# Double-buffering the discarded elementwise output of the row-max reduction in a hand-synchronised attention and FFN block

A Trainium2 kernel in raw Bass, reviewed for correctness before it was run.

## The reference

~~~python
import numpy as np
import jax
import jax.numpy as jnp
def _softmax(x, axis=-1):
    return jax.nn.softmax(x, axis=axis)
def _gelu(x):
    return jax.nn.gelu(x, approximate=True)
def _silu(x):
    return jax.nn.silu(x)
def _sigmoid(x):
    return jax.nn.sigmoid(x)
def _layernorm(x, axis=-1, eps=1e-05):
    m = jnp.mean(x, axis=axis, keepdims=True)
    v = jnp.var(x, axis=axis, keepdims=True)
    return (x - m) / jnp.sqrt(v + eps)
def _scatter_add(tgt, idx, src, axis=0):
    return tgt.at[idx].add(src)
def _segment_sum(src, seg, n):
    return jax.ops.segment_sum(src, seg, n)
kernel_name = 'mk_seq_postln_d1_jaxref_r4_b56138'
def setup_inputs(seed: int=0):
    np.random.seed(seed)
    _w = jnp.asarray
    def _L0_attn_setup():
        import jax, jax.numpy as jnp
        import numpy as np
        import math
        D_MODEL = 512
        NUM_HEADS = 16
        HEAD_DIM = D_MODEL // NUM_HEADS
        key = jax.random.key(seed)
        k_x, k_wqkv, k_bqkv, k_wo, k_bo = jax.random.split(key, 5)
        B, S = (2, 512)
        scale = 1.0 / math.sqrt(D_MODEL)
        return {'x': jax.random.normal(k_x, (B, S, D_MODEL), dtype=jnp.float32), 'w_qkv': jax.random.normal(k_wqkv, (3 * D_MODEL, D_MODEL), dtype=jnp.float32) * scale, 'b_qkv': jax.random.normal(k_bqkv, (3 * D_MODEL,), dtype=jnp.float32) * 0.01, 'w_out': jax.random.normal(k_wo, (D_MODEL, D_MODEL), dtype=jnp.float32) * scale, 'b_out': jax.random.normal(k_bo, (D_MODEL,), dtype=jnp.float32) * 0.01}
    _L0_attn_in = _L0_attn_setup()
    def _L0_ffn_setup():
        import jax, jax.numpy as jnp
        import numpy as np
        ZERO_POINT = 128.0
        def _dequant(wq, scale):
            return (wq.astype(jnp.float32) - ZERO_POINT) * scale[:, None]
        key = jax.random.key(seed)
        ks = jax.random.split(key, 7)
        H, I = (512, 2048)
        B, S = (2, 512)
        hidden_state = jax.random.normal(ks[0], (B, S, H), dtype=jnp.float32)
        gate_w = jax.random.randint(ks[1], (I, H), 0, 64, dtype=jnp.int32)
        up_w = jax.random.randint(ks[2], (I, H), 0, 64, dtype=jnp.int32)
        down_w = jax.random.randint(ks[3], (H, I), 0, 64, dtype=jnp.int32)
        gate_scale = jax.random.uniform(ks[4], (I,), dtype=jnp.float32) * 0.02
        up_scale = jax.random.uniform(ks[5], (I,), dtype=jnp.float32) * 0.02
        down_scale = jax.random.uniform(ks[6], (H,), dtype=jnp.float32) * 0.02
        return {'hidden_state': hidden_state, 'gate_w': gate_w, 'gate_scale': gate_scale, 'up_w': up_w, 'up_scale': up_scale, 'down_w': down_w, 'down_scale': down_scale}
    _L0_ffn_in = _L0_ffn_setup()
    _d = {'L0_attn_x': _L0_attn_in['x'], 'L0_attn_w_qkv': _L0_attn_in['w_qkv'], 'L0_attn_b_qkv': _L0_attn_in['b_qkv'], 'L0_attn_w_out': _L0_attn_in['w_out'], 'L0_attn_b_out': _L0_attn_in['b_out'], 'L0_ffn_gate_w': _L0_ffn_in['gate_w'], 'L0_ffn_gate_scale': _L0_ffn_in['gate_scale'], 'L0_ffn_up_w': _L0_ffn_in['up_w'], 'L0_ffn_up_scale': _L0_ffn_in['up_scale'], 'L0_ffn_down_w': _L0_ffn_in['down_w'], 'L0_ffn_down_scale': _L0_ffn_in['down_scale']}
    _x0 = _d['L0_attn_x']
    _d['L0_attn_x'] = jax.random.normal(jax.random.fold_in(jax.random.key(seed), 1), (4, 512, 512), dtype=_x0.dtype)
    del _x0
    return _d
def reference(L0_attn_x, L0_attn_w_qkv, L0_attn_b_qkv, L0_attn_w_out, L0_attn_b_out, L0_ffn_gate_w, L0_ffn_gate_scale, L0_ffn_up_w, L0_ffn_up_scale, L0_ffn_down_w, L0_ffn_down_scale):
    def _L0_attn_ref(x, w_qkv, b_qkv, w_out, b_out):
        import jax, jax.numpy as jnp
        import numpy as np
        import math
        D_MODEL = 512
        NUM_HEADS = 16
        HEAD_DIM = D_MODEL // NUM_HEADS
        B, S, D = x.shape
        H, Hd = (NUM_HEADS, HEAD_DIM)
        qkv = jnp.einsum('bsd,ed->bse', x, w_qkv) + b_qkv
        qkv = qkv.reshape(B, S, 3, H, Hd)
        q = jnp.transpose(qkv[:, :, 0], (0, 2, 1, 3))
        k = jnp.transpose(qkv[:, :, 1], (0, 2, 1, 3))
        v = jnp.transpose(qkv[:, :, 2], (0, 2, 1, 3))
        scores = jnp.einsum('bhqd,bhkd->bhqk', q, k) / math.sqrt(Hd)
        causal = jnp.triu(jnp.full((S, S), -jnp.inf, dtype=scores.dtype), k=1)
        scores = scores + causal[None, None]
        attn = jax.nn.softmax(scores, axis=-1)
        out = jnp.einsum('bhqk,bhkd->bhqd', attn, v)
        out = jnp.transpose(out, (0, 2, 1, 3)).reshape(B, S, D)
        return jnp.einsum('bsd,ed->bse', out, w_out) + b_out
    def _L0_ffn_ref(hidden_state, gate_w, gate_scale, up_w, up_scale, down_w, down_scale):
        import jax, jax.numpy as jnp
        import numpy as np
        ZERO_POINT = 128.0
        def _dequant(wq, scale):
            return (wq.astype(jnp.float32) - ZERO_POINT) * scale[:, None]
        Wg = _dequant(gate_w, gate_scale)
        Wu = _dequant(up_w, up_scale)
        Wd = _dequant(down_w, down_scale)
        g = jnp.einsum('bsh,ih->bsi', hidden_state, Wg)
        u = jnp.einsum('bsh,ih->bsi', hidden_state, Wu)
        h = jax.nn.silu(g) * u
        return jnp.einsum('bsi,hi->bsh', h, Wd)
    x = L0_attn_x
    x = _layernorm(x + _L0_attn_ref(x, L0_attn_w_qkv, L0_attn_b_qkv, L0_attn_w_out, L0_attn_b_out), axis=-1)
    x = _layernorm(x + _L0_ffn_ref(x, L0_ffn_gate_w, L0_ffn_gate_scale, L0_ffn_up_w, L0_ffn_up_scale, L0_ffn_down_w, L0_ffn_down_scale), axis=-1)
    return x
_drawn_inputs = setup_inputs
def setup_inputs(seed=0):
    import zlib
    import numpy as np
    out = dict(_drawn_inputs(seed))
    spreads = {}
    factors = {}
    for name, (base, spread) in spreads.items():
        noise = np.random.default_rng([zlib.crc32(name.encode()), seed]).standard_normal(out[name].shape)
        drawn = base * np.exp(spread * noise) if base else spread * noise
        out[name] = jnp.asarray(drawn.astype(out[name].dtype))
    for name, factor in factors.items():
        out[name] = (out[name] * factor).astype(out[name].dtype)
    return out
~~~

## The kernel before

This version failed with a data race:

~~~text
RaceCondition: Single-core race (core 0)
WRITE(masked) without proper synchronization with prior op WRITE(masked) which is DVE instruction #33, but this WRITE is only synchronized with DVE instructions through #30.
Prior Instruction I-1182 : DVE TENSOR_TENSOR_REDUCE_ADD_MAX wait:S[score_full]>=R[DVE_tmp_1178] out=[dt.float32@masked_set:[[512, 128], [1, 128]], dt.float32@row_max_set:[[16, 128], [1, 1]]] in=[dt.float32@bank2_set:[[512, 128], [1, 128]], dt.float32@causal_set+384:[[512, 128], [1, 128]], -300000000000000000000000000000000000000, 1] isa_opcode=174 verify=True op_name=TENSOR_TENSOR_REDUCE_ADD_MAX rd1_en=True subdim=0 shape=CustomDveShape.TTSS imm2=0.0 row=1 perf_max=0 stateful=False 
Current Instruction I-1187 : DVE TENSOR_TENSOR_REDUCE_ADD_MAX wait:S[score_full]>=R[DVE_tmp_1183] out=[dt.float32@masked_set:[[512, 128], [1, 256]], dt.float32@row_max_set+4:[[16, 128], [1, 1]]] in=[dt.float32@bank3_set:[[512, 128], [1, 256]], dt.float32@causal_set+256:[[512, 128], [1, 256]], -300000000000000000000000000000000000000, 1] isa_opcode=174 verify=True op_name=TENSOR_TENSOR_REDUCE_ADD_MAX rd1_en=True subdim=0 shape=CustomDveShape.TTSS imm2=0.0 row=1 perf_max=0 stateful=False 
~~~

~~~python
import concourse.bass as bass
from concourse import mybir
from contextlib import ExitStack
def postln_block_kernel(nc: bass.Bass, x, w_qkv, b_qkv, w_out, b_out, gate_w, gate_scale, up_w, up_scale,
                        down_w, down_scale, out):
    F32, F32R, I32 = mybir.dt.float32, mybir.dt.float32r, mybir.dt.int32
    ALU, ACT = mybir.AluOpType, mybir.ActivationFunctionType
    P = 128
    B, S, D = x.shape
    HD = 32
    H = D // HD
    I = gate_w.shape[0]
    ND = D // P
    NT = S // P
    NI = I // P
    HG = P // HD
    NG = H // HG
    NE = 3 * D
    SLOTS = HG * NT
    SCALE = float(HD) ** -0.5
    EPS = 1e-5
    ZERO_POINT = 128.0
    FLOOR = -3.0e38
    NW = (NE + D) // P
    TPR = 4
    NROUND = NW // TPR
    STAT = 3 * HD
    JOB_V = ND + 2
    JOB_M = ND + 2 + NT + 2
    JOB_O = JOB_M + 3 * (NG - 2) + 2
    def job_qk(g, n):
        return (ND, JOB_V + NT, *range(JOB_M + 1, JOB_O, 3))[g] + n
    def job_max(g):
        return JOB_M + min(3 * g, 3 * (NG - 2) + 1)
    y1_dram = nc.dram_tensor("y1_scratch", (B * S, D), F32, kind="Internal").ap()
    x_v = x.rearrange("b (t p) d -> b p t d", p=P)
    y1_v = y1_dram.rearrange("(b t p) d -> b p t d", p=P, t=NT)
    out_v = out.rearrange("b (t p) d -> b p t d", p=P)
    gate_v = gate_w.rearrange("(r s p) d -> r p s d", p=P, s=TPR)
    up_v = up_w.rearrange("(r s p) d -> r p s d", p=P, s=TPR)
    down_v = down_w.rearrange("(t p) (s c) -> t p s c", p=P, c=D)
    ctx = ExitStack()
    with ctx:
        def sb(name, shape, dt=F32, where=ctx):
            return where.enter_context(nc.sbuf_tensor(name, shape, dt))
        def sem(name):
            return ctx.enter_context(nc.semaphore(name))
        ident = sb("ident", [P, P])
        x_tok = sb("x_tok", [P, NT, D])
        xT_hi = sb("xT_hi", [P, ND, S], F32R)
        xT_lo = sb("xT_lo", [P, ND, S], F32R)
        z_tok = sb("z_tok", [P, 2, D])
        ln_stat = sb("ln_stat", [P, 6])
        ln_mv = sb("ln_mv", [P, 2])
        ln_var = sb("ln_var", [P, 1])
        ln_rstd = sb("ln_rstd", [P, 1])
        half_power = sb("half_power", [P, 1])
        att = ExitStack()
        wT_hi = sb("wT_hi", [P, ND, NE + D], F32R, att)
        wT_lo = sb("wT_lo", [P, ND, NE + D], F32R, att)
        q_stack = [sb(f"q_stack{i}", [P, HG, S], F32R, att) for i in range(2)]
        k_stack = [sb(f"k_stack{i}", [P, HG, S], F32R, att) for i in range(2)]
        q_hi = sb("q_hi", [P, S], F32R, att)
        q_lo = sb("q_lo", [P, S], F32R, att)
        k_hi = sb("k_hi", [P, S], F32R, att)
        k_lo = sb("k_lo", [P, S], F32R, att)
        v_tok = sb("v_tok", [P, NT, D], F32, att)
        probs = sb("probs", [P, NT, HG, S], F32, att)
        w_stage = probs
        attT_hi = sb("attT_hi", [P, NG, S], F32R, att)
        attT_lo = sb("attT_lo", [P, NG, S], F32R, att)
        attT = sb("attT", [P, S], F32, att)
        inv_sum = sb("inv_sum", [P, S], F32, att)
        masked = sb("masked", [P, S], F32, att)
        causal = sb("causal", [P, S], F32, att)
        ones = sb("ones", [P, HD], F32, att)
        row_max = sb("row_max", [P, NT, HG], F32, att)
        neg_max = sb("neg_max", [P, NT, HG, 2], F32R, att)
        max_rows = sb("max_rows", [2 * HG, S], F32R, att)
        bias_qk = sb("bias_qk", [P, 2 * NG], F32, att)
        bias_v = sb("bias_v", [P, D], F32, att)
        bias_o = sb("bias_o", [P, D], F32, att)
        att.close()
        ffn = ExitStack()
        gateT = sb("gateT", [P, ND, I], F32R, ffn)
        upT = sb("upT", [P, ND, I], F32R, ffn)
        downT = sb("downT", [P, NI, D], F32R, ffn)
        w_int = sb("w_int", [P, 2, TPR, D], I32, ffn)
        w_shift = sb("w_shift", [P, 2, D], F32, ffn)
        silu = sb("silu", [P, 2, S], F32, ffn)
        hid = sb("hid", [P, S], F32, ffn)
        hid_hi = sb("hid_hi", [P, 2, S], F32R, ffn)
        hid_lo = sb("hid_lo", [P, 2, S], F32R, ffn)
        g_scale = sb("g_scale", [P, NI], F32, ffn)
        u_scale = sb("u_scale", [P, NI], F32, ffn)
        d_scale = sb("d_scale", [P, D], F32, ffn)
        ffn.close()
        bank = [ctx.enter_context(nc.psum_tensor(f"bank{i}", [P, 512], F32)) for i in range(8)]
        pj, score, scoreT, pv_acc, sum_acc = bank[0:2], bank[2:4], bank[4:6], bank[6], bank[7]
        gate_acc, up_acc, down_acc = bank[0:2], bank[2:4], bank[4:8]
        consts_ready = sem("consts_ready")
        pool_step = sem("pool_step")
        bias_loaded = sem("bias_loaded")
        w_loaded = [sem(f"w_loaded{r}") for r in range(NROUND)]
        w_full = sem("w_full")
        w_hi_done = sem("w_hi_done")
        w_free = sem("w_free")
        x_loaded = sem("x_loaded")
        xT_full = sem("xT_full")
        xT_hi_done = sem("xT_hi_done")
        xT_done = sem("xT_done")
        xb_done = sem("xb_done")
        v_full = sem("v_full")
        v_done = sem("v_done")
        qk_full = sem("qk_full")
        qk_hi_done = sem("qk_hi_done")
        qk_lo_done = sem("qk_lo_done")
        stacked = sem("stacked")
        stacks_set = sem("stacks_set")
        score_full = sem("score_full")
        max_done = sem("max_done")
        max_hi_done = sem("max_hi_done")
        max_split = sem("max_split")
        maxT_full = sem("maxT_full")
        max_rows_done = sem("max_rows_done")
        max_placed = sem("max_placed")
        scoreT_full = sem("scoreT_full")
        exp_done = sem("exp_done")
        probs_masked = sem("probs_masked")
        pv_full = sem("pv_full")
        inv_done = sem("inv_done")
        att_done = sem("att_done")
        att_hi_done = sem("att_hi_done")
        att_ready = sem("att_ready")
        o_full = sem("o_full")
        z_done = sem("z_done")
        stat_done = sem("stat_done")
        mv_done = sem("mv_done")
        var_done = sem("var_done")
        rstd_done = sem("rstd_done")
        y1_done = sem("y1_done")
        y1_stored = [sem(f"y1_stored{i}") for i in range(2)]
        scales_loaded = sem("scales_loaded")
        fw_loaded = [sem(f"fw_loaded{i}") for i in range(2)]
        fw_shifted = sem("fw_shifted")
        fw_full = sem("fw_full")
        fw_free = sem("fw_free")
        y_loaded = sem("y_loaded")
        yT_full = sem("yT_full")
        yT_hi_done = sem("yT_hi_done")
        yT_done = sem("yT_done")
        gate_full = sem("gate_full")
        up_full = sem("up_full")
        silu_done = sem("silu_done")
        hid_done = sem("hid_done")
        hid_hi_done = sem("hid_hi_done")
        hid_ready = sem("hid_ready")
        down_full = sem("down_full")
        d_done = sem("d_done")
        z2_done = sem("z2_done")
        stat2_done = sem("stat2_done")
        mv2_done = sem("mv2_done")
        var2_done = sem("var2_done")
        rstd2_done = sem("rstd2_done")
        out_done = sem("out_done")
        out_stored = [sem(f"out_stored{i}") for i in range(2)]
        NFW = 2 * NI + ND * NI // TPR
        FW_ROUNDS = NFW // TPR
        block = ctx.enter_context(nc.Block())
        def wait_alone(eng, sem, value):
            value = eng.to_reg(value)
            eng.wait_ge(consts_ready, 1)
            eng.wait_ge(sem, value)
        def ffn_weight_place(n):
            if n < NI:
                return gateT[:, :, n * P:(n + 1) * P]
            if n < 2 * NI:
                return upT[:, :, (n - NI) * P:(n - NI + 1) * P]
            t, s = divmod(n - 2 * NI, TPR)
            return downT[:, TPR * s:TPR * (s + 1), t * P:(t + 1) * P]
        def evict_ffn_weight(eng, n, copy):
            eng.wait_ge(fw_full, n + 1)
            copy(ffn_weight_place(n), pj[n % 2][:, :].rearrange("p (c e) -> p c e", c=TPR)).then_inc(fw_free, 1)
        def shift_ffn_weight(dve, n):
            r, s = divmod(n, TPR)
            dve.wait_ge(fw_loaded[r % 2], 16 * (r // 2 + 1))
            if n >= 2:
                dve.wait_ge(fw_full, n - 1)
            nc.vector.tensor_scalar(w_shift[:, n % 2, :], w_int[:, r % 2, s, :], -ZERO_POINT, None,
                                    ALU.add).then_inc(fw_shifted, 1)
        def residual(dve, b, t):
            dve.wait_ge(o_full, b * NT + t + 1)
            dve.wait_ge(xb_done, b * NT + t + 1)
            dve.wait_ge(y1_stored[t % 2], b * (NT // 2 * 16) + t // 2 * 16)
            nc.vector.tensor_tensor(z_tok[:, t % 2, :], pj[t % 2][:, :], x_tok[:, t, :], ALU.add).then_inc(z_done, 1)
            dve.wait_ge(z_done, b * NT + t + 1)
        def down_sum(dve, b, t):
            dve.wait_ge(down_full, (b + 1) * NI)
            dve.wait_ge(out_stored[t % 2], b * (NT // 2 * 16) + t // 2 * 16)
            nc.vector.tensor_tensor(z_tok[:, t % 2, :], down_acc[t][:, :], d_scale[:, :], ALU.mult).then_inc(d_done, 1)
            dve.wait_ge(d_done, b * NT + t + 1)
            nc.vector.tensor_tensor(z_tok[:, t % 2, :], z_tok[:, t % 2, :], x_tok[:, t, :], ALU.add).then_inc(z2_done, 1)
            dve.wait_ge(z2_done, b * NT + t + 1)
        def layer_norm(dve, b, make_sum, stat, mv, var, rstd, done):
            for t in range(NT):
                make_sum(t)
                z = z_tok[:, t % 2, :]
                nc.vector.bn_stats(ln_stat[:, :], z).then_inc(stat, 1)
                wait_alone(dve, stat, b * NT + t + 1)
                nc.vector.bn_aggr(ln_mv[:, :], ln_stat[:, :]).then_inc(mv, 1)
                dve.wait_ge(mv, b * NT + t + 1)
                nc.vector.tensor_scalar(ln_var[:, :], ln_mv[:, 1:2], EPS, None, ALU.add).then_inc(var, 1)
                dve.wait_ge(rstd, b * NT + t + 1)
                nc.vector.tensor_scalar(z, z, ln_mv[:, 0:1], ln_rstd[:, 0:1], ALU.subtract, ALU.mult).then_inc(done, 1)
        def split_product(acc, a_hi, a_lo, b_hi, b_lo, first, last):
            nc.tensor.matmul(acc, a_hi, b_hi, start=first, stop=False)
            nc.tensor.matmul(acc, a_hi, b_lo, start=False, stop=False)
            return nc.tensor.matmul(acc, a_lo, b_hi, start=False, stop=last)
        @block.sync
        def _(sp):
            with nc.allow_non_contiguous_dma(reason="a bias per partition"):
                sp.dma_start(bias_qk[:, :], b_qkv[0:2 * D].rearrange("(c p) -> p c", p=P)).then_inc(bias_loaded, 16)
            sp.dma_start(bias_v[:, :], b_qkv[2 * D:3 * D].partition_broadcast(P)).then_inc(bias_loaded, 16)
            sp.dma_start(bias_o[:, :], b_out.partition_broadcast(P)).then_inc(bias_loaded, 16)
            for r in range(NROUND):
                src = w_qkv[r * TPR * P:(r + 1) * TPR * P, :] if r < NE // (TPR * P) else w_out
                sp.dma_start(w_stage[:, r, :, :], src.rearrange("(s p) d -> p s d", p=P)).then_inc(w_loaded[r], 16)
            with sp.Fori(0, B) as b:
                wait_alone(sp, z_done, b * NT)
                sp.dma_start(x_tok[:, :, :], x_v[bass.ds(b, 1)].rearrange("o p t d -> (o p) t d")).then_inc(x_loaded, 16)
                def stack(g):
                    wait_alone(sp, qk_lo_done, b * 2 * NG + 2 * (g + 1))
                    if g >= 2:
                        sp.wait_ge(scoreT_full, b * NG * SLOTS + (g - 1) * SLOTS)
                    for j in range(HG):
                        rows = slice(HD * j, HD * (j + 1))
                        for n, (qs, ks) in enumerate(((q_hi, k_hi), (q_hi, k_lo), (q_lo, k_hi))):
                            to = slice(HD * n, HD * (n + 1))
                            sp.dma_start(q_stack[g % 2][to, j, :].bitcast(F32),
                                         qs[rows, :].bitcast(F32)).then_inc(stacked, 16)
                            sp.dma_start(k_stack[g % 2][to, j, :].bitcast(F32),
                                         ks[rows, :].bitcast(F32)).then_inc(stacked, 16)
                def place_max(g):
                    sp.wait_ge(max_rows_done, b * NG + g + 1)
                    for j in range(HG):
                        sp.dma_start(q_stack[g % 2][STAT:STAT + 2, j, :].bitcast(F32),
                                     max_rows[2 * j:2 * j + 2, :].bitcast(F32)).then_inc(max_placed, 16)
                stack(0)
                stack(1)
                place_max(0)
                for g in range(NG):
                    if g + 1 < NG:
                        place_max(g + 1)
                    if g + 2 < NG:
                        stack(g + 2)
                for t in range(NT):
                    wait_alone(sp, y1_done, b * NT + t + 1)
                    sp.dma_start(y1_v[bass.ds(b, 1), :, t, :].rearrange("o p d -> (o p) d"),
                                 z_tok[:, t % 2, :]).then_inc(y1_stored[t % 2], 16)
            for i in range(2):
                sp.wait_ge(y1_stored[i], 16 * B * NT // 2)
            with nc.allow_non_contiguous_dma(reason="a scale per partition"):
                sp.dma_start(g_scale[:, :], gate_scale.rearrange("(c p) -> p c", p=P)).then_inc(scales_loaded, 16)
                sp.dma_start(u_scale[:, :], up_scale.rearrange("(c p) -> p c", p=P)).then_inc(scales_loaded, 16)
            sp.dma_start(d_scale[:, :], down_scale.partition_broadcast(P)).then_inc(scales_loaded, 16)
            for r in range(FW_ROUNDS):
                if r >= 2:
                    sp.wait_ge(fw_shifted, (r - 1) * TPR)
                if r < NI // TPR:
                    src = gate_v[r]
                elif r < 2 * NI // TPR:
                    src = up_v[r - NI // TPR]
                else:
                    src = down_v[r - 2 * NI // TPR]
                sp.dma_start(w_int[:, r % 2, :, :], src).then_inc(fw_loaded[r % 2], 16)
            with sp.Fori(0, B) as b:
                wait_alone(sp, z2_done, b * NT)
                sp.dma_start(x_tok[:, :, :], y1_v[bass.ds(b, 1)].rearrange("o p t d -> (o p) t d")).then_inc(y_loaded, 16)
                for t in range(NT):
                    wait_alone(sp, out_done, b * NT + t + 1)
                    sp.dma_start(out_v[bass.ds(b, 1), :, t, :].rearrange("o p d -> (o p) d"),
                                 z_tok[:, t % 2, :]).then_inc(out_stored[t % 2], 16)
            for i in range(2):
                sp.wait_ge(out_stored[i], 16 * B * NT // 2)
        @block.gpsimd
        def _(pool):
            nc.gpsimd.memset(ident[:, :], 0.0)
            nc.gpsimd.memset(causal[:, :], 0.0)
            nc.gpsimd.memset(ones[:, :], 1.0)
            nc.gpsimd.memset(half_power[:, :], -0.5).then_inc(pool_step, 1)
            pool.wait_ge(pool_step, 1)
            nc.gpsimd.affine_select(out=ident[:, :], in_=ident[:, :], compare_op=ALU.not_equal, fill=1.0, base=0,
                                    pattern=[[-1, P]], channel_multiplier=1)
            nc.gpsimd.affine_select(out=causal[:, S - P:S], in_=causal[:, S - P:S], compare_op=ALU.is_ge, fill=FLOOR,
                                    base=0, pattern=[[-1, P]], channel_multiplier=1).then_inc(consts_ready, 1)
            with pool.Fori(0, B) as b:
                pool.wait_ge(bias_loaded, 48)
                pool.wait_ge(xT_full, (b + 1) * ND)
                for t in range(NT):
                    nc.gpsimd.tensor_tensor(x_tok[:, t, :], x_tok[:, t, :], bias_o[:, :], ALU.add).then_inc(xb_done, 1)
                for g in range(NG):
                    for kb in range(NT):
                        wait_alone(pool, exp_done, b * NG * SLOTS + g * SLOTS + HG * (kb + 1))
                        tri = probs[:, kb, :, kb * P:(kb + 1) * P]
                        nc.gpsimd.affine_select(out=tri, in_=tri, compare_op=ALU.is_ge, fill=0.0, base=0,
                                                pattern=[[0, HG], [1, P]],
                                                channel_multiplier=-1).then_inc(probs_masked, 1)
                for t in range(NT):
                    pool.wait_ge(var_done, b * NT + t + 1)
                    nc.gpsimd.tensor_tensor(ln_rstd[:, :], ln_var[:, :], half_power[:, :], ALU.pow).then_inc(rstd_done, 1)
            with pool.Fori(0, B) as b:
                for t in range(NT):
                    pool.wait_ge(var2_done, b * NT + t + 1)
                    nc.gpsimd.tensor_tensor(ln_rstd[:, :], ln_var[:, :], half_power[:, :], ALU.pow).then_inc(rstd2_done, 1)
        @block.scalar
        def _(act):
            with act.Fori(0, NROUND) as r:
                for s in range(TPR):
                    act.wait_ge(w_full, r * TPR + s + 1)
                    nc.scalar.activation(wT_hi[:, :, bass.ds(r * (TPR * P) + s * P, P)],
                                         pj[s % 2][:, :].rearrange("p (c e) -> p c e", c=ND),
                                         ACT.Copy).then_inc(w_hi_done, 1)
            act.wait_ge(bias_loaded, 48)
            with act.Fori(0, B) as b:
                for c in range(ND):
                    act.wait_ge(xT_full, b * ND + c + 1)
                    nc.scalar.activation(xT_hi[:, c, :], pj[c % 2][:, :], ACT.Copy).then_inc(xT_hi_done, 1)
                def split_hi(g, n):
                    act.wait_ge(qk_full, b * 2 * NG + 2 * g + n + 1)
                    if g >= 1:
                        act.wait_ge(stacked, (b * NG + g) * (6 * HG * 16))
                    nc.scalar.activation((q_hi, k_hi)[n][:, :], pj[job_qk(g, n) % 2][:, :], ACT.Identity,
                                         bias=bias_qk[:, n * NG + g:n * NG + g + 1]).then_inc(qk_hi_done, 1)
                split_hi(0, 0)
                split_hi(0, 1)
                split_hi(1, 0)
                split_hi(1, 1)
                for g in range(NG):
                    for s in range(SLOTS):
                        kb, j = divmod(s, HG)
                        act.wait_ge(scoreT_full, b * NG * SLOTS + g * SLOTS + s + 1)
                        nc.scalar.activation(probs[:, kb, j, kb * P:S], scoreT[s % 2][:, 0:S - kb * P], ACT.Exp,
                                             scale=SCALE).then_inc(exp_done, 1)
                        if g + 2 < NG and s == 5:
                            split_hi(g + 2, 0)
                        if g + 2 < NG and s == 11:
                            split_hi(g + 2, 1)
                    act.wait_ge(att_done, b * NG + g + 1)
                    nc.scalar.activation(attT_hi[:, g, :], attT[:, :], ACT.Copy).then_inc(att_hi_done, 1)
            for n in range(NFW):
                if n % 2 == 0:
                    evict_ffn_weight(act, n, lambda o, i: nc.scalar.activation(o, i, ACT.Copy))
            act.wait_ge(scales_loaded, 48)
            with act.Fori(0, B) as b:
                for c in range(ND):
                    act.wait_ge(yT_full, b * ND + c + 1)
                    nc.scalar.activation(xT_hi[:, c, :], bank[c % 4][:, :], ACT.Copy).then_inc(yT_hi_done, 1)
                def hidden_hi(i):
                    act.wait_ge(hid_done, b * NI + i + 1)
                    if i >= 2:
                        act.wait_ge(down_full, b * NI + i - 1)
                    nc.scalar.activation(hid_hi[:, i % 2, :], hid[:, :], ACT.Copy).then_inc(hid_hi_done, 1)
                for i in range(NI):
                    act.wait_ge(gate_full, b * NI + i + 1)
                    nc.scalar.activation(silu[:, i % 2, :], gate_acc[i % 2][:, :], ACT.Silu,
                                         scale=g_scale[:, i:i + 1]).then_inc(silu_done, 1)
                    hidden_hi(i)
        @block.vector
        def _(dve):
            for i in range(2):
                nc.vector.memset(k_stack[i][STAT:P, :, :].bitcast(F32), 1.0)
                last = nc.vector.memset(q_stack[i][STAT:P, :, :].bitcast(F32), 0.0)
            last.then_inc(stacks_set, 1)
            with dve.Fori(0, NROUND) as r:
                for s in range(TPR):
                    col = bass.ds(r * (TPR * P) + s * P, P)
                    dve.wait_ge(w_hi_done, r * TPR + s + 1)
                    nc.vector.tensor_tensor(wT_lo[:, :, col], pj[s % 2][:, :].rearrange("p (c e) -> p c e", c=ND),
                                            wT_hi[:, :, col].bitcast(F32), ALU.subtract).then_inc(w_free, 1)
            dve.wait_ge(bias_loaded, 48)
            dve.wait_ge(consts_ready, 1)
            with dve.Fori(0, B) as b:
                for c in range(ND):
                    dve.wait_ge(xT_hi_done, b * ND + c + 1)
                    nc.vector.tensor_tensor(xT_lo[:, c, :], pj[c % 2][:, :], xT_hi[:, c, :].bitcast(F32),
                                            ALU.subtract).then_inc(xT_done, 1)
                def split_lo(g, n):
                    dve.wait_ge(qk_hi_done, b * 2 * NG + 2 * g + n + 1)
                    nc.vector.scalar_tensor_tensor(
                        out=(q_lo, k_lo)[n][:, :], in0=pj[job_qk(g, n) % 2][:, :],
                        scalar=bias_qk[:, n * NG + g:n * NG + g + 1], in1=(q_hi, k_hi)[n][:, :].bitcast(F32),
                        op0=ALU.add, op1=ALU.subtract).then_inc(qk_lo_done, 1)
                def tile_max(g, s):
                    j, qb = divmod(s, NT)
                    w = (qb + 1) * P
                    wait_alone(dve, score_full, b * NG * SLOTS + g * SLOTS + s + 1)
                    nc.vector.tensor_tensor_reduce(
                        out=masked[:, 0:w], in0=score[s % 2][:, 0:w], in1=causal[:, S - w:S], scale=1.0, scalar=FLOOR,
                        op0=ALU.add, op1=ALU.max, accum_out=row_max[:, qb, j:j + 1]).then_inc(max_done, 1)
                def split_max(g):
                    dve.wait_ge(max_done, b * NG * SLOTS + (g + 1) * SLOTS)
                    nc.vector.tensor_scalar(neg_max[:, :, :, 0], row_max[:, :, :], -1.0, None,
                                            ALU.mult).then_inc(max_hi_done, 1)
                    dve.wait_ge(max_hi_done, b * NG + g + 1)
                    nc.vector.scalar_tensor_tensor(out=neg_max[:, :, :, 1], in0=row_max[:, :, :], scalar=-1.0,
                                                   in1=neg_max[:, :, :, 0].bitcast(F32), op0=ALU.mult,
                                                   op1=ALU.subtract).then_inc(max_split, 1)
                def keep_max_rows(g):
                    dve.wait_ge(maxT_full, b * NG + g + 1)
                    if g >= 1:
                        dve.wait_ge(max_placed, (b * NG + g) * (HG * 16))
                    nc.vector.tensor_copy(max_rows[:, :], pj[job_max(g) % 2][0:2 * HG, :]).then_inc(max_rows_done, 1)
                def normalise(g):
                    dve.wait_ge(pv_full, b * NG + g + 1)
                    nc.vector.reciprocal(inv_sum[:, :], sum_acc[:, :]).then_inc(inv_done, 1)
                    dve.wait_ge(inv_done, b * NG + g + 1)
                    nc.vector.tensor_tensor(attT[:, :], pv_acc[:, :], inv_sum[:, :], ALU.mult).then_inc(att_done, 1)
                    dve.wait_ge(att_hi_done, b * NG + g + 1)
                    nc.vector.tensor_tensor(attT_lo[:, g, :], attT[:, :], attT_hi[:, g, :].bitcast(F32),
                                            ALU.subtract).then_inc(att_ready, 1)
                split_lo(0, 0)
                split_lo(0, 1)
                for t in range(NT):
                    dve.wait_ge(v_full, b * NT + t + 1)
                    nc.vector.tensor_tensor(v_tok[:, t, :], pj[t % 2][:, :], bias_v[:, :], ALU.add).then_inc(v_done, 1)
                split_lo(1, 0)
                split_lo(1, 1)
                for s in range(SLOTS):
                    tile_max(0, s)
                split_max(0)
                keep_max_rows(0)
                for g in range(NG):
                    for s in range(SLOTS):
                        if g + 1 < NG:
                            tile_max(g + 1, s)
                        if g + 2 < NG and s == 5:
                            split_lo(g + 2, 0)
                        if g + 2 < NG and s == 11:
                            split_lo(g + 2, 1)
                    if g + 1 < NG:
                        split_max(g + 1)
                        keep_max_rows(g + 1)
                    normalise(g)
                layer_norm(dve, b, lambda t: residual(dve, b, t), stat_done, mv_done, var_done, rstd_done, y1_done)
            for n in range(NFW):
                shift_ffn_weight(dve, n)
                if n >= 2 and (n - 2) % 2 == 1:
                    evict_ffn_weight(dve, n - 2, nc.vector.tensor_copy)
            evict_ffn_weight(dve, NFW - 1, nc.vector.tensor_copy)
            dve.wait_ge(scales_loaded, 48)
            with dve.Fori(0, B) as b:
                for c in range(ND):
                    dve.wait_ge(yT_hi_done, b * ND + c + 1)
                    nc.vector.tensor_tensor(xT_lo[:, c, :], bank[c % 4][:, :], xT_hi[:, c, :].bitcast(F32),
                                            ALU.subtract).then_inc(yT_done, 1)
                for i in range(NI):
                    dve.wait_ge(up_full, b * NI + i + 1)
                    dve.wait_ge(silu_done, b * NI + i + 1)
                    nc.vector.scalar_tensor_tensor(out=hid[:, :], in0=up_acc[i % 2][:, :], scalar=u_scale[:, i:i + 1],
                                                   in1=silu[:, i % 2, :], op0=ALU.mult,
                                                   op1=ALU.mult).then_inc(hid_done, 1)
                    dve.wait_ge(hid_hi_done, b * NI + i + 1)
                    nc.vector.tensor_tensor(hid_lo[:, i % 2, :], hid[:, :], hid_hi[:, i % 2, :].bitcast(F32),
                                            ALU.subtract).then_inc(hid_ready, 1)
                layer_norm(dve, b, lambda t: down_sum(dve, b, t), stat2_done, mv2_done, var2_done, rstd2_done, out_done)
        @block.tensor
        def _(pe):
            pe.wait_ge(consts_ready, 1)
            for r in range(NROUND):
                pe.wait_ge(w_loaded[r], 16)
                for s in range(TPR):
                    n = r * TPR + s
                    if n >= 2:
                        pe.wait_ge(w_free, n - 1)
                    for c in range(ND):
                        last = nc.tensor.transpose(pj[n % 2][:, c * P:(c + 1) * P], w_stage[:, r, s, c * P:(c + 1) * P],
                                                   ident[:, :])
                    last.then_inc(w_full, 1)
            pe.wait_ge(w_free, NW)
            pe.wait_ge(stacks_set, 1)
            with pe.Fori(0, B) as b:
                def pj_bank(n):
                    m = n - 2
                    if m < 0:
                        pe.wait_ge(z_done, b * NT)
                    elif m < ND:
                        pe.wait_ge(xT_done, b * ND + m + 1)
                    elif m >= JOB_O:
                        pe.wait_ge(z_done, b * NT + m - JOB_O + 1)
                    elif JOB_V <= m < JOB_V + NT:
                        pe.wait_ge(v_done, b * NT + m - JOB_V + 1)
                    else:
                        for g in range(NG):
                            if m == job_max(g):
                                pe.wait_ge(max_rows_done, b * NG + g + 1)
                            for i in range(2):
                                if m == job_qk(g, i):
                                    pe.wait_ge(qk_lo_done, b * 2 * NG + 2 * g + i + 1)
                    return pj[n % 2]
                def project(g, n):
                    acc = pj_bank(job_qk(g, n))
                    e = slice(n * D + g * P, n * D + (g + 1) * P)
                    for c in range(ND):
                        first, final = c == 0, c == ND - 1
                        nc.tensor.matmul(acc[:, :], wT_hi[:, c, e], xT_hi[:, c, :], start=first, stop=False)
                        yield
                        nc.tensor.matmul(acc[:, :], wT_hi[:, c, e], xT_lo[:, c, :], start=False, stop=False)
                        yield
                        last = nc.tensor.matmul(acc[:, :], wT_lo[:, c, e], xT_hi[:, c, :], start=False, stop=final)
                        if final:
                            last.then_inc(qk_full, 1)
                        yield
                def scores(g, s):
                    j, qb = divmod(s, NT)
                    w = (qb + 1) * P
                    if s == 0:
                        pe.wait_ge(stacked, (b * NG + g + 1) * (6 * HG * 16))
                    if g > 0 or s >= 2:
                        pe.wait_ge(max_done, b * NG * SLOTS + g * SLOTS + s - 1)
                    nc.tensor.matmul(score[s % 2][:, 0:w], q_stack[g % 2][0:STAT, j, qb * P:(qb + 1) * P],
                                     k_stack[g % 2][0:STAT, j, 0:w], start=True, stop=True).then_inc(score_full, 1)
                def scores_transposed(g, s):
                    kb, j = divmod(s, HG)
                    if s == 0:
                        pe.wait_ge(max_placed, (b * NG + g + 1) * (HG * 16))
                    if g > 0 or s >= 2:
                        pe.wait_ge(exp_done, b * NG * SLOTS + g * SLOTS + s - 1)
                    nc.tensor.matmul(scoreT[s % 2][:, 0:S - kb * P], k_stack[g % 2][:, j, kb * P:(kb + 1) * P],
                                     q_stack[g % 2][:, j, kb * P:S], start=True, stop=True).then_inc(scoreT_full, 1)
                def weighted_values(g, kb):
                    if kb == 0:
                        pe.wait_ge(att_done, b * NG + g)
                    pe.wait_ge(probs_masked, (b * NG + g) * NT + kb + 1)
                    for j in range(HG):
                        h = g * HG + j
                        rows = slice(j * HD, (j + 1) * HD)
                        nc.tensor.matmul(pv_acc[rows, kb * P:S], v_tok[:, kb, h * HD:(h + 1) * HD],
                                         probs[:, kb, j, kb * P:S], start=kb == 0, stop=kb == NT - 1)
                    for j in range(HG):
                        rows = slice(j * HD, (j + 1) * HD)
                        last = nc.tensor.matmul(sum_acc[rows, kb * P:S], ones[:, :], probs[:, kb, j, kb * P:S],
                                                start=kb == 0, stop=kb == NT - 1)
                    if kb == NT - 1:
                        last.then_inc(pv_full, 1)
                def max_to_rows(g):
                    acc = pj_bank(job_max(g))
                    pe.wait_ge(max_split, b * NG + g + 1)
                    for qb in range(NT):
                        last = nc.tensor.transpose(acc[0:2 * HG, qb * P:(qb + 1) * P],
                                                   neg_max[:, qb, :, :].bitcast(F32).rearrange("p j n -> p (j n)"),
                                                   ident[:, :])
                    last.then_inc(maxT_full, 1)
                pe.wait_ge(x_loaded, b * 16 + 16)
                for c in range(ND):
                    acc = pj_bank(c)
                    for t in range(NT):
                        last = nc.tensor.transpose(acc[:, t * P:(t + 1) * P], x_tok[:, t, c * P:(c + 1) * P], ident[:, :])
                    last.then_inc(xT_full, 1)
                pe.wait_ge(xT_done, (b + 1) * ND)
                for n in range(2):
                    for _ in project(0, n):
                        pass
                for t in range(NT):
                    acc = pj_bank(JOB_V + t)
                    tok = slice(t * P, (t + 1) * P)
                    for c in range(ND):
                        last = split_product(acc[:, :], xT_hi[:, c, tok], xT_lo[:, c, tok], wT_hi[:, c, 2 * D:3 * D],
                                             wT_lo[:, c, 2 * D:3 * D], c == 0, c == ND - 1)
                    last.then_inc(v_full, 1)
                for n in range(2):
                    for _ in project(1, n):
                        pass
                for s in range(SLOTS):
                    scores(0, s)
                max_to_rows(0)
                for g in range(NG):
                    for s in range(SLOTS):
                        if s == 0 and g + 2 < NG:
                            work = project(g + 2, 0)
                        if s == 6 and g + 2 < NG:
                            work = project(g + 2, 1)
                        if g + 1 < NG:
                            scores(g + 1, s)
                        scores_transposed(g, s)
                        if g + 2 < NG and s < 12:
                            next(work)
                            next(work)
                        if s % HG == HG - 1 and s >= HG:
                            weighted_values(g, s // HG - 1)
                    weighted_values(g, NT - 1)
                    if g + 1 < NG:
                        max_to_rows(g + 1)
                pe.wait_ge(att_ready, (b + 1) * NG)
                for t in range(NT):
                    acc = pj_bank(JOB_O + t)
                    tok = slice(t * P, (t + 1) * P)
                    for c in range(NG):
                        last = split_product(acc[:, :], attT_hi[:, c, tok], attT_lo[:, c, tok], wT_hi[:, c, NE:NE + D],
                                             wT_lo[:, c, NE:NE + D], c == 0, c == NG - 1)
                    last.then_inc(o_full, 1)
            for n in range(NFW):
                pe.wait_ge(fw_shifted, n + 1)
                if n >= 2:
                    pe.wait_ge(fw_free, n - 1)
                else:
                    pe.wait_ge(z_done, B * NT)
                for c in range(TPR):
                    last = nc.tensor.transpose(pj[n % 2][:, c * P:(c + 1) * P], w_shift[:, n % 2, c * P:(c + 1) * P],
                                               ident[:, :])
                last.then_inc(fw_full, 1)
            pe.wait_ge(fw_free, NFW)
            with pe.Fori(0, B) as b:
                def gate_up(i):
                    cols = slice(i * P, (i + 1) * P)
                    if i >= 2:
                        pe.wait_ge(hid_done, b * NI + i - 1)
                    for w, acc, full in ((gateT, gate_acc, gate_full), (upT, up_acc, up_full)):
                        for c in range(ND):
                            nc.tensor.matmul(acc[i % 2][:, :], w[:, c, cols], xT_hi[:, c, :], start=c == 0, stop=False)
                            last = nc.tensor.matmul(acc[i % 2][:, :], w[:, c, cols], xT_lo[:, c, :], start=False,
                                                    stop=c == ND - 1)
                        last.then_inc(full, 1)
                def down(i):
                    pe.wait_ge(hid_ready, b * NI + i + 1)
                    if i == 0:
                        pe.wait_ge(d_done, b * NT)
                    for t in range(NT):
                        tok = slice(t * P, (t + 1) * P)
                        nc.tensor.matmul(down_acc[t][:, :], hid_hi[:, i % 2, tok], downT[:, i, :], start=i == 0, stop=False)
                        last = nc.tensor.matmul(down_acc[t][:, :], hid_lo[:, i % 2, tok], downT[:, i, :], start=False,
                                                stop=i == NI - 1)
                    last.then_inc(down_full, 1)
                pe.wait_ge(y_loaded, b * 16 + 16)
                pe.wait_ge(hid_done, b * NI)
                for c in range(ND):
                    for t in range(NT):
                        last = nc.tensor.transpose(bank[c][:, t * P:(t + 1) * P], x_tok[:, t, c * P:(c + 1) * P], ident[:, :])
                    last.then_inc(yT_full, 1)
                pe.wait_ge(yT_done, (b + 1) * ND)
                gate_up(0)
                for i in range(1, NI):
                    gate_up(i)
                    down(i - 1)
                down(NI - 1)
_INS = ['L0_attn_x', 'L0_attn_w_qkv', 'L0_attn_b_qkv', 'L0_attn_w_out', 'L0_attn_b_out', 'L0_ffn_gate_w',
        'L0_ffn_gate_scale', 'L0_ffn_up_w', 'L0_ffn_up_scale', 'L0_ffn_down_w', 'L0_ffn_down_scale']
def kernel(**inputs):
    import numpy as _np
    import concourse.bacc as _bacc
    from concourse import mybir as _mybir
    from concourse.bass_utils import run_bass_kernel_spmd as _run
    nc = _bacc.Bacc("TRN2", target_bir_lowering=False, num_devices=1)
    arrays, args = {}, []
    for name in _INS:
        a = _np.ascontiguousarray(inputs[name])
        arrays[f"in_{name}_dram"] = a
        args.append(nc.dram_tensor(f"in_{name}_dram", a.shape, _mybir.dt.from_np(a.dtype), kind="ExternalInput").ap())
    shape = inputs['L0_attn_x'].shape
    args.append(nc.dram_tensor("out_0_dram", shape, _mybir.dt.float32, kind="ExternalOutput").ap())
    postln_block_kernel(nc, *args)
    r = _run(nc, [arrays], core_ids=[0])
    return r.results[0]["out_0_dram"]
~~~

## The change

The kernel runs a post-LN transformer block in raw Bass: split-precision fp32r attention with a causal softmax, a residual layer norm, then an int-quantised SwiGLU FFN and a second layer norm. The row-max step must write its full elementwise sum somewhere, although only `row_max` is used. The change gives that scratch `masked` two halves selected by `s % 2`, matching the two `score` banks. The handshake that recycles a score bank then also orders the reuse of each scratch half.

~~~diff
--- before.py
+++ after.py
@@ -70,9 +70,9 @@
         attT_hi = sb("attT_hi", [P, NG, S], F32R, att)
         attT_lo = sb("attT_lo", [P, NG, S], F32R, att)
         attT = sb("attT", [P, S], F32, att)
         inv_sum = sb("inv_sum", [P, S], F32, att)
-        masked = sb("masked", [P, S], F32, att)
+        masked = sb("masked", [P, 2, S], F32, att)
         causal = sb("causal", [P, S], F32, att)
         ones = sb("ones", [P, HD], F32, att)
         row_max = sb("row_max", [P, NT, HG], F32, att)
         neg_max = sb("neg_max", [P, NT, HG, 2], F32R, att)
@@ -394,9 +394,9 @@
                     j, qb = divmod(s, NT)
                     w = (qb + 1) * P
                     wait_alone(dve, score_full, b * NG * SLOTS + g * SLOTS + s + 1)
                     nc.vector.tensor_tensor_reduce(
-                        out=masked[:, 0:w], in0=score[s % 2][:, 0:w], in1=causal[:, S - w:S], scale=1.0, scalar=FLOOR,
+                        out=masked[:, s % 2, 0:w], in0=score[s % 2][:, 0:w], in1=causal[:, S - w:S], scale=1.0, scalar=FLOOR,
                         op0=ALU.add, op1=ALU.max, accum_out=row_max[:, qb, j:j + 1]).then_inc(max_done, 1)
                 def split_max(g):
                     dve.wait_ge(max_done, b * NG * SLOTS + (g + 1) * SLOTS)
                     nc.vector.tensor_scalar(neg_max[:, :, :, 0], row_max[:, :, :], -1.0, None,
~~~

## The check

The check is the build for the chip, then a run in the instruction-level simulator with its race detector on. The run must end, and the outputs must be finite and agree with the reference within bounds. The ways it can end:

A. it passes
B. a data race: two accesses to the same memory (SBUF, PSUM or DRAM) that nothing orders, a PSUM bank conflict among them
C. a semaphore race: a wait that different increments can meet, or an increment or clear that is not ordered with a wait and can change what the wait sees
D. deadlock or hang: instructions wait on each other for ever, whether the build finds the cycle, the simulator stops, or the run times out
E. NaN or inf turns up in an output or on the way
F. wrong values: finite, but they differ from the reference by more than the check allows
G. a read of memory that was never written or still holds another tile's data, or an access out of bounds
H. the build refuses the kernel: no space, an operand or instruction that the hardware rules do not allow, or a check of the builder such as low-precision accumulation
I. the chip stops the program with an error

## The review, before the run

**`masked`, the changed buffer.** `tile_max(g, s)` and `tile_max(g, s + 2)` now share a half.
- The later one waits `score_full` at s + 3. PE issues that matmul only after `pe.wait_ge(max_done, b * NG * SLOTS + g * SLOTS + s - 1)`, which for slot s + 2 is s + 1, the completion of slot s.
- Slots 0 and 1 of a new group follow `split_max`, which waits for all 16. `SLOTS` is even, so the parity holds across groups.
- Nothing reads `masked`. The reported write-after-write is closed.

**Space.** The persistent tensors take about 29.3 KB per partition and the attention set about 180.6 KB. The total is near 209.9 KB against about 212,800 bytes usable (the Trainium skill, "SBUF — State Buffer"). It fits. The FFN set starts at the same base and is smaller.

**Attention, traced past the old stop.**
- `row_max` and `neg_max`: the next writes follow `maxT_full`, which follows `max_split`. Safe.
- `max_rows`: guarded by `max_placed`, whose groups never overlap in flight. Safe.
- `stacked`: 24 DMAs × 16 = 384 per group. `split_hi` waits for the previous group's total, so two groups never mix. Safe.
- `q_stack` reuse: `scoreT_full` ≥ (g − 1) × 16 covers group g − 2. Safe.
- `pj` jobs: max 12, 15, 18, 19; qk 13/14 and 16/17; output 20 to 23. Each waits for job n − 2. Safe.
- `project` yields 12 times and is advanced 12 times. No cycle found.
- `probs`: group g + 1 is written after `scores_transposed(g + 1, ·)`, which PE issues after `weighted_values(g, 3)`. Safe.
- `inv_sum` and `attT`: at g = 3 the `inv_done` wait also covers the earlier `attT_lo` read. Safe.
- Layer norm: `z_done`, `stat`, `mv`, `var`, `rstd` and `y1_stored` cover every reuse.

**FFN weight preparation, the place that deserves the least trust.** `evict_ffn_weight` ends in `.then_inc(fw_free, 1)` and runs on two engines: ACT for even n, DVE for odd n. Before transpose n, PE waits `pe.wait_ge(fw_free, n - 1)` and then overwrites `pj[n % 2]`, which evict n − 2 reads. The count n − 1 is meant to say that evicts 0 to n − 2 are done, but evict n − 1 may also have finished, and nothing orders it behind evict n − 2.
- n = 2: PE needs one increment. ACT's evict 0 is intended. DVE's evict 1 needs only `shift(3)` and `fw_full` ≥ 2, both possible while evict 0 is unfinished.
- n = 3: PE needs two. ACT's evicts 0 and 2 satisfy it while DVE still owes evict 1 from `pj[1]`.
- n = 4r + 1: DVE does evict 4r − 1 only after `shift(4r + 1)`, which sits behind the next weight DMA. ACT's evict 4r can arrive at a similar time, so actual timing is close.

So one wait can be met by different increments. If the wrong one meets it, PE also writes a bank that another engine is still reading, which is a bank collision (the Trainium skill, "PSUM — Partial Sum Buffer"). The detector could report the semaphore or the bank; the ambiguous wait at n = 2 exists whatever order the increments arrive in. Separate semaphores for ACT and DVE, each with its own count, would remove it.

**Later doubt.** `hid(i)` overwrites `hid` while only `hid(i - 1)` is known complete. DVE's own `hid_lo(i - 1)` read has no wait behind it. This is a same-engine write after read, and because it comes after the weight phase it is less likely to be reported.

**Other checks.**
- `w_int` reload: guarded by `fw_shifted`.
- `w_shift`: guarded by `fw_full`.
- FFN tensors lying over attention memory: loads start after all `y1_stored`.
- `y1_dram` read after write: ordered.
- Numerics: the mask floor of −3e38 stays finite, the shifted integer weights are exact, and masked exponents stay small.

A 11%, B 27%, C 52%, D 2%, E 1%, F 3%, G 1%, H 2%, I 1%

Forecast: C

## The result

The version failed with a semaphore race.

~~~text
SemaphoreRace: DVE (I-1640) increments semaphore 151:fw_free from 1 to 2 and is not ordered after PE (I-3014)'s wait for it >= 1, which can be met by Activation (I-875) (incremented it to 1) and also by this update: on hardware the wait may pass after either.
~~~

## The repair

A later version passed the same check. Against the failing version:

~~~diff
--- before.py
+++ after.py
@@ -88,7 +88,7 @@
         w_int = sb("w_int", [P, 2, TPR, D], I32, ffn)
         w_shift = sb("w_shift", [P, 2, D], F32, ffn)
         silu = sb("silu", [P, 2, S], F32, ffn)
-        hid = sb("hid", [P, S], F32, ffn)
+        hid = sb("hid", [P, 2, S], F32, ffn)
         hid_hi = sb("hid_hi", [P, 2, S], F32R, ffn)
         hid_lo = sb("hid_lo", [P, 2, S], F32R, ffn)
         g_scale = sb("g_scale", [P, NI], F32, ffn)
@@ -144,7 +144,7 @@
         fw_loaded = [sem(f"fw_loaded{i}") for i in range(2)]
         fw_shifted = sem("fw_shifted")
         fw_full = sem("fw_full")
-        fw_free = sem("fw_free")
+        fw_free = [sem("fw_free_act"), sem("fw_free_dve")]
         y_loaded = sem("y_loaded")
         yT_full = sem("yT_full")
         yT_hi_done = sem("yT_hi_done")
@@ -180,7 +180,7 @@
             return downT[:, TPR * s:TPR * (s + 1), t * P:(t + 1) * P]
         def evict_ffn_weight(eng, n, copy):
             eng.wait_ge(fw_full, n + 1)
-            copy(ffn_weight_place(n), pj[n % 2][:, :].rearrange("p (c e) -> p c e", c=TPR)).then_inc(fw_free, 1)
+            copy(ffn_weight_place(n), pj[n % 2][:, :].rearrange("p (c e) -> p c e", c=TPR)).then_inc(fw_free[n % 2], 1)
         def shift_ffn_weight(dve, n):
             r, s = divmod(n, TPR)
             dve.wait_ge(fw_loaded[r % 2], 16 * (r // 2 + 1))
@@ -359,7 +359,7 @@
                     act.wait_ge(hid_done, b * NI + i + 1)
                     if i >= 2:
                         act.wait_ge(down_full, b * NI + i - 1)
-                    nc.scalar.activation(hid_hi[:, i % 2, :], hid[:, :], ACT.Copy).then_inc(hid_hi_done, 1)
+                    nc.scalar.activation(hid_hi[:, i % 2, :], hid[:, i % 2, :], ACT.Copy).then_inc(hid_hi_done, 1)
                 for i in range(NI):
                     act.wait_ge(gate_full, b * NI + i + 1)
                     nc.scalar.activation(silu[:, i % 2, :], gate_acc[i % 2][:, :], ACT.Silu,
@@ -456,11 +456,11 @@
                 for i in range(NI):
                     dve.wait_ge(up_full, b * NI + i + 1)
                     dve.wait_ge(silu_done, b * NI + i + 1)
-                    nc.vector.scalar_tensor_tensor(out=hid[:, :], in0=up_acc[i % 2][:, :], scalar=u_scale[:, i:i + 1],
+                    nc.vector.scalar_tensor_tensor(out=hid[:, i % 2, :], in0=up_acc[i % 2][:, :], scalar=u_scale[:, i:i + 1],
                                                    in1=silu[:, i % 2, :], op0=ALU.mult,
                                                    op1=ALU.mult).then_inc(hid_done, 1)
                     dve.wait_ge(hid_hi_done, b * NI + i + 1)
-                    nc.vector.tensor_tensor(hid_lo[:, i % 2, :], hid[:, :], hid_hi[:, i % 2, :].bitcast(F32),
+                    nc.vector.tensor_tensor(hid_lo[:, i % 2, :], hid[:, i % 2, :], hid_hi[:, i % 2, :].bitcast(F32),
                                             ALU.subtract).then_inc(hid_ready, 1)
                 layer_norm(dve, b, lambda t: down_sum(dve, b, t), stat2_done, mv2_done, var2_done, rstd2_done, out_done)
         @block.tensor
@@ -601,14 +601,15 @@
             for n in range(NFW):
                 pe.wait_ge(fw_shifted, n + 1)
                 if n >= 2:
-                    pe.wait_ge(fw_free, n - 1)
+                    pe.wait_ge(fw_free[n % 2], n // 2)
                 else:
                     pe.wait_ge(z_done, B * NT)
                 for c in range(TPR):
                     last = nc.tensor.transpose(pj[n % 2][:, c * P:(c + 1) * P], w_shift[:, n % 2, c * P:(c + 1) * P],
                                                ident[:, :])
                 last.then_inc(fw_full, 1)
-            pe.wait_ge(fw_free, NFW)
+            for i in range(2):
+                pe.wait_ge(fw_free[i], NFW // 2)
             with pe.Fori(0, B) as b:
                 def gate_up(i):
                     cols = slice(i * P, (i + 1) * P)
~~~

## Which parts matter

Each of these was run through the same check:

- only the part of the repair at lines 91 to 91 (from `hid = sb("hid", [P, S], F32, ffn)`) of the failing version: was refused by the build ("AssertionError: activation free size mismatch: AP[0] has 512 elements per partition, AP[1] has 1024 elements per partition /   line 660, in kernel: postln_block_kernel(nc, *args) /   line 315, in postln_block_kernel: @block.scalar")
- only the part of the repair at lines 459 to 459 (from `nc.vector.scalar_tensor_tensor(out=hid[:, :], in0=up_acc[i % 2][:, :],`) of the failing version: was refused by the build ("IndexError: too many indices for AP: access pattern is 2-dimensional, but 3 were indexed /   line 660, in kernel: postln_block_kernel(nc, *args) /   line 368, in postln_block_kernel: @block.vector")
- only the part of the repair at lines 463 to 463 (from `nc.vector.tensor_tensor(hid_lo[:, i % 2, :], hid[:, :], hid_hi[:, i % `) of the failing version: was refused by the build ("IndexError: too many indices for AP: access pattern is 2-dimensional, but 3 were indexed /   line 660, in kernel: postln_block_kernel(nc, *args) /   line 368, in postln_block_kernel: @block.vector")
- the repair without its part at lines 91 to 91 (from `hid = sb("hid", [P, S], F32, ffn)`) of the failing version: was refused by the build ("IndexError: too many indices for AP: access pattern is 2-dimensional, but 3 were indexed /   line 661, in kernel: postln_block_kernel(nc, *args) /   line 315, in postln_block_kernel: @block.scalar")
- the repair without its part at lines 459 to 459 (from `nc.vector.scalar_tensor_tensor(out=hid[:, :], in0=up_acc[i % 2][:, :],`) of the failing version: was refused by the build ("AssertionError: scalar_tensor_tensor free size mismatch: AP[0] has 1024 elements per partition, AP[1] has 512 elements per partition /   line 661, in kernel: postln_block_kernel(nc, *args) /   line 368, in postln_block_kernel: @block.vector")
- the repair without its part at lines 463 to 463 (from `nc.vector.tensor_tensor(hid_lo[:, i % 2, :], hid[:, :], hid_hi[:, i % `) of the failing version: was refused by the build ("AssertionError: tensor_tensor free size mismatch: AP[0] has 512 elements per partition, AP[1] has 1024 elements per partition /   line 661, in kernel: postln_block_kernel(nc, *args) /   line 368, in postln_block_kernel: @block.vector")

## Why

The fault is one counter with two writers. `evict_ffn_weight` ends in `.then_inc(fw_free, 1)`. ACT calls it for even n (`if n % 2 == 0:`). DVE calls it for odd n (`if n >= 2 and (n - 2) % 2 == 1:`, plus the last one). PE waits `pe.wait_ge(fw_free, n - 1)` before transpose n overwrites `pj[n % 2]`.

The bank that transpose n needs free was read by evict n − 2. The count n − 1 is meant to stand for evicts 0 to n − 2. A shared counter only says that some n − 1 evicts have finished.

The message can be placed exactly. The PE loop over n is unrolled, and a wait for 1 occurs only at n = 2. ACT's first increment is evict 0, which took the counter to 1. DVE reaches its first evict in its own trip n = 3, where it evicts n − 2 = 1. That is the update from 1 to 2.

The code order is as follows.
- PE: transposes 0 and 1, then the wait for `fw_free` ≥ 1, then transpose 2 into `pj[0]`.
- ACT: evict 0 from `pj[0]`, after `fw_full` ≥ 1.
- DVE: shift 3, after `fw_full` ≥ 2, then evict 1, also after `fw_full` ≥ 2.

Evict 1 depends on transposes 0 and 1, both of which precede PE's wait. It does not depend on PE having passed that wait, nor on ACT's evict 0. So evict 1 can supply the first increment while ACT still owes its read of `pj[0]`. In this run ACT came first, and the checker still objected because either update could meet the wait. Later waits have the same weakness: at n = 3, PE needs two increments, and ACT's evicts 0 and 2 would do while DVE still owes evict 1.

The repair gives each engine its own semaphore, `fw_free = [sem("fw_free_act"), sem("fw_free_dve")]`. The increment becomes `.then_inc(fw_free[n % 2], 1)` and the wait becomes `pe.wait_ge(fw_free[n % 2], n // 2)`. For even n the evicts 0, 2, …, n − 2 number n/2. For odd n the evicts 1, 3, …, n − 2 number (n − 1)/2. Both equal `n // 2`.

Each counter now rises in one engine's order. The next increment on it is evict n, which waits `fw_full` ≥ n + 1 and so follows transpose n and the wait before it. No other update can meet the wait. This is a cure, because the wait now means that evict n − 2 has finished. The closing wait becomes `NFW // 2` = 24 on each semaphore. The old total of 48 needed every evict and was sound in itself, but it must follow the split.

The `hid` lines have no part in this message. They give `hid` two halves. In the failing version `hid(i)` could follow DVE's own `hid_lo(i - 1)` read with no wait on it. With two halves, the previous use of a half is trip i − 2. `gate_up(i)` follows `down(i - 2)` in PE's order, and that waits for `hid_ready` of i − 2.

The partial runs split the `hid` edits from one another, and all were refused by the build over shapes or indexing. They show that these edits belong together, not whether the checker needed them. The `fw_free` edits alone, the part of the repair that answers this message, were not run.

The `masked` change did its job. DVE's attention loop precedes this point in its program and raised no further report, and the passing version keeps the two halves.

## On a chip

Yes, if DVE's evict 1 finishes before ACT's evict 0: PE could then overwrite `pj[0]` before ACT has finished reading it, and in that case weights in `gateT` would be wrong. If the accesses overlap in time, the Trainium skill, "PSUM — Partial Sum Buffer", says such a same-bank access raises a collision error and that colliding reads mostly return wrong data. That the order is possible rests on the code; how often a chip would take it was not run.

## The review in hindsight

The review named the fault and chose the right letter. The deciding step was to ask which engine makes each increment of `fw_free`, and then to work n = 2 with numbers: "DVE's evict 1 needs only `shift(3)` and `fw_full` ≥ 2, both possible while evict 0 is unfinished." That is the wait and the pair of updates in the tool's message. It also kept semaphore race above data race for a sound reason: the wait is ambiguous whichever increment arrives first. The repair it proposed, one semaphore per engine with its own count, is the one that was made for `fw_free`.

It correctly cleared `masked` by following `max_done` through PE to the next `score_full`. The doubt over `hid` named a reuse that no wait orders in the failing version, and the later version gave `hid` two halves. Whether the checker would have reported it is not shown, so the review's "less likely to be reported" remains open.

## What to carry to other kernels

When a semaphore is incremented by more than one engine, test each wait below the full total: list which increments could supply that count, not just which were intended. If an increment from another engine can arrive before the waiter passes, give each engine its own semaphore, recount the waits, and make the same list again for each new counter. When a change clears one race report, read on through the later phases of the kernel, because here the next stop lay in code the change never touched.
